# A change to a kernel

A Trainium2 kernel in raw Bass for eight cores. Each change is traced through the code before it is run; then its result is given, and at the end why.

## The inputs

The reference program's inputs, by name, type and shape, before any split over the cores:

~~~text
L0_attn_hidden_states: float32 [4, 4096, 1024]
L0_attn_Wqkv_kernel: float32 [1024, 3072]
L0_attn_Wqkv_bias: float32 [3072]
L0_attn_Wo_kernel: float32 [1024, 1024]
L0_attn_Wo_bias: float32 [1024]
L0_attn_rope_cache: float32 [256, 32, 2]
L0_ffn_W_r: float32 [1024, 1024]
L0_ffn_W_k: float32 [1024, 1024]
L0_ffn_W_v: float32 [1024, 1024]
L0_ffn_mu_r: float32 [1024]
L0_ffn_mu_k: float32 [1024]
~~~

## The kernel

This version passes the check below. Parts that the changes do not touch are left out, as marked.

~~~python
import numpy as np
import ml_dtypes
import concourse.bass as bass
import concourse.mybir as mybir
from concourse.bass_utils import run_bass_kernel_spmd
from contextlib import ExitStack
F32 = mybir.dt.float32
F16 = mybir.dt.float16
BF16 = mybir.dt.bfloat16
AF = mybir.ActivationFunctionType
ALU = mybir.AluOpType
AX = mybir.AxisListType
AP = bass.AP
NH, HD, DM = 16, 64, 1024
# ... lines 15 to 23 stand in the diff
XPAR = {1: 0, 3: 1}
def units_of_ffn():
    order, kind_no = {}, {}
    for st in GROUPS:
        n, kn = 0, {"k": 0, "r": 0, "v": 0}
# ... lines 29 to 36 left out
        for kind in "krv":
# ... lines 38 to 41 left out
for _key, _n in UN.items():
    ORDER_KIND[_key[0]][_n] = (_key[1], UK[_key])
# ... lines 44 to 51 stand in the diff
    count, at = [0] * 8, {}
    for ph, t in plan:
# ... lines 54 to 63 stand in the diff
        u += [("k", 0), ("k", 1)]
# ... lines 65 to 73 stand in the diff
    return u
U2, EA, EO = {}, {}, {}
U2_LIST = []
for _t in range(STEPS):
    for _u in units_of_step(_t):
        if _u is not None:
# ... lines 80 to 82 left out
            if _u[0] in "bo":
                EO[key] = len(EO) + 1
# ... lines 85 to 91 stand in the diff
SLOT_V2, SLOT_O2 = SLOT_K, SLOT_R
SLOTS = {1: dict(k=SLOT_K, r=SLOT_R, v=SLOT_V), 3: dict(k=SLOT_K2, r=SLOT_Q2, v=SLOT_V)}
def build_nc():
    nc = bass.Bass("TRN2", target_bir_lowering=False)
    dt = nc.dram_tensor
    x0_d = dt("x0", [NT * 128, DM], F32, kind="ExternalInput").ap()
    wqkv_d = dt("wqkv", [DM, 3 * DM], F32, kind="ExternalInput").ap()
    wqkvb_d = dt("wqkvb", [1, 3 * DM], F32, kind="ExternalInput").ap()
    bvt_d = dt("bvt", [128, 8], F32, kind="ExternalInput").ap()
    wo_d = dt("wo", [DM, DM], F32, kind="ExternalInput").ap()
    wob_d = dt("wob", [1, DM], F32, kind="ExternalInput").ap()
    wr_d = dt("wr", [DM, DM], F32, kind="ExternalInput").ap()
    wk_d = dt("wk", [DM, DM], F32, kind="ExternalInput").ap()
# ... lines 105 to 121 stand in the diff
    bsel_sb = sb("bsel_sb", [128, 1], F32)
    bns = sb("bns", [128, 2, 12], F32)
# ... lines 124 to 126 left out
    knq = sb("knq", [128, NT + 1, 2], F32)
    nall = sb("nall", [128, 128, 2], F32)
    kq = sb("kq", [128, NT + 1, 2], F32)
    cb = sb("cb", [128, NT], F32)
# ... lines 131 to 134 left out
    ffn, att = {}, {}
    FFN_TILES = [("lnf", [128, 2, 8, 272], F16), ("d_fm", [128, 8, 256], F16),
                 ("xk1", [128, 8, 512], F16), ("xr1", [128, 8, 512], F16),
                 ("kf1", [128, 8, 512], F16), ("xk0", [128, 8, 512], F16), ("xr0", [128, 8, 512], F16),
# ... lines 139 to 150 stand in the diff
    with ExitStack() as s2:
        for n, s, d in ATT_TILES:
            att[n] = s2.enter_context(nc.sbuf_tensor(n, s, d))
    pj = st.enter_context(nc.psum_tensor("pj", [128, 2, 512], F32))
    pv = st.enter_context(nc.psum_tensor("pv", [128, 2, 512], F32))
    sc = st.enter_context(nc.psum_tensor("sc", [128, 2, 1024], F32))
    def bank(st_, n):
        b = (n + (2 if st_ == 3 else 0)) % 8
        if b < 2:
            return pj[:, b, :]
# ... lines 161 to 174 stand in the diff
    xrb = [ffn["xr0"], ffn["xr1"]]
    kfb = [ffn["kf0"], ffn["kf1"]]
    lnf, d_fm, th, t_sb = ffn["lnf"], ffn["d_fm"], ffn["th"], ffn["t_sb"]
    def gpsimd_program(g):
# ... lines 179 to 182 left out
        def weights(sl, src, cols, sem, lo=0, n=DM):
            g.dma_start(w_sb[:, sl, :, lo:lo + n],
                        AP(src.tensor, cols + lo, [[src.shape[1], 128], [128 * src.shape[1], 8], [1, n]])
                        ).then_inc(S[sem], 16)
        def rstd(n):
            s = n % 4
            g.wait_ge(S["stt"], n + 1)
# ... lines 190 to 195 stand in the diff
        g.wait_ge(S["pre"], 1)
# ... lines 197 to 201 left out
        for n in range(2, 4):
            rstd(n)
# ... lines 204 to 222 stand in the diff
            step(g.tensor_scalar(cbt[:, 0:1], kq[:, a, 0:1], kq[:, b, 0:1], kq[:, c, 0:1], ALU.max, ALU.max))
            g.wait_ge(S["pl"], own[0])
            step(g.tensor_tensor(cbt[:, 1:2], cbt[:, 0:1], kq[:, i + 1, 1:2], ALU.mult))
            g.wait_ge(S["pl"], own[0])
# ... lines 227 to 262 stand in the diff
            y.wait_ge(S["ap"], LN[stg, t] + 1)
            if p >= 2:
                y.wait_ge(S[f"mxr_{stg}"], p - 1)
                y.wait_ge(S[f"pc_{stg}"], p)
            y.dma_start(lnf[:, p % 2, :, o:o + 128], ln_tm[:, LN[stg, t] % 2, :], transpose=True
                        ).then_inc(S[tp_of((stg, t))[0]], 16)
        def ffn_store(stg, t):
# ... lines 270 to 362 stand in the diff
                        y.wait_ge(S["tk"], 16 * NT)
# ... lines 364 to 387 stand in the diff
                    u = UK[stg, "k", g, j]
# ... lines 389 to 400 left out
            elif kind == "r":
                for i in range(len(GROUPS[stg][g])):
                    for js in range(2):
                        a.wait_ge(S[f"mr_{stg}"], UK[stg, "r", g, (i, js)] + 1)
                        if g >= 1 and i == 0 and js == 0:
                            m = len(GROUPS[stg][g - 1]) - 1
                            a.wait_ge(S[f"ev_{stg}"], UK[stg, "v", g - 1, (m, 1)] + 1)
# ... lines 408 to 419 stand in the diff
                    a.wait_ge(S["score"], p + 1)
                    if n == 0:
                        a.wait_ge(S["cb"], i)
# ... lines 423 to 428 left out
                if u is not None and u[0] in "kqv":
# ... lines 430 to 438 left out
                    elif name == "q":
                        if t >= 2:
                            a.wait_ge(S["rq"], t - 1)
                            a.wait_ge(S["sqq"], t - 1)
                        dst = att["q_tm"][:, 512 * js:512 * (js + 1)]
# ... lines 444 to 463 stand in the diff
        own[0] += 1
        return inst.then_inc(S["dve"], 1)
    def stats(v, key):
# ... lines 467 to 476 stand in the diff
        v.wait_ge(S["dve"], own[0])
        v.bn_aggr(mv[:, n % 4, 0:2], bns[:, n % 2, :]).then_inc(S["stt"], 1)
    def apply(v, key):
        n = LN[key]
        x = xtile(2, 1) if key[1] == "H" else xtile(*key)
        v.wait_ge(S["rs"], n + 1)
        if n >= 2:
            sem, val = tp_of(LN_LIST[n - 2])
            v.wait_ge(S[sem], val)
        v.tensor_scalar(ln_tm[:, n % 2, :], x, mv[:, n % 4, 0:1], mv[:, n % 4, 3:4], ALU.subtract, ALU.mult
                        ).then_inc(S["ap"], 1)
    def mix_delta(v, stg, p):
        g, tl, o = PAIRS[stg][p]
        b = p % 2
        col = AP(lnf, b * 8 * 272 + 15, [[2 * 8 * 272, 128], [272, 8], [1, 1]])
        end = AP(lnf, (1 - b) * 8 * 272 + 271, [[2 * 8 * 272, 128], [272, 8], [1, 1]])
        for t in tl:
            sem, val = tp_of((stg, t))
            v.wait_ge(S[sem], val)
        if stg == 1 and p == 0:
            v.memset(col, 0.0).then_inc(S["pc_1"], 1)
        elif stg == 3 and p == 0:
            v.wait_ge(S["hc"], 1)
            v.tensor_copy(col, AP(hcol, 0, [[8, 128], [1, 8], [1, 1]])).then_inc(S["pc_3"], 1)
        elif tl[0] == FIRST:
            v.wait_ge(S["cst"], 64)
            v.tensor_scalar(col, end, bsel_sb[:, 0:1], None, ALU.mult).then_inc(S[f"pc_{stg}"], 1)
        else:
            v.tensor_copy(col, end).then_inc(S[f"pc_{stg}"], 1)
        v.wait_ge(S[f"pc_{stg}"], p + 1)
        step(v.tensor_tensor(d_fm[:, :, :], lnf[:, b, :, 16:272], lnf[:, b, :, 15:271], ALU.subtract))
    def mix_part(v, stg, p, which, lo, hi):
        g, tl, o = PAIRS[stg][p]
        b = p % 2
        dst = (xkb if which == "k" else xrb)[(g + XPAR[stg]) % 2]
        moff = 8 if which == "k" else 0
        if lo == 0:
            v.wait_ge(S["dve"], own[0])
            if g >= 2:
                last = 7 if which == "k" else (len(GROUPS[stg][g - 2]) - 1, 1)
                v.wait_ge(S[f"m{which}_{stg}"], UK[stg, which, g - 2, last] + 1)
        for c in range(lo, hi):
            inst = v.scalar_tensor_tensor(dst[:, c, o:o + 256], d_fm[:, c, :], negmu[:, moff + c:moff + c + 1],
                                          lnf[:, b, c, 16:272], ALU.mult, ALU.add)
        if hi == 8:
            inst.then_inc(S[f"mx{which}_{stg}"], 1)
    def mix(v, stg, p):
        mix_delta(v, stg, p)
        mix_part(v, stg, p, "k", 0, 8)
        mix_part(v, stg, p, "r", 0, 8)
    def norm_pair(v, stg, a, b):
        stats(v, (stg, a))
        stats(v, (stg, b))
        apply(v, (stg, a))
        apply(v, (stg, b))
    def v_block(v, stg, g):
# ... lines 533 to 538 left out
        before = None
        for i in range(n):
            for js in range(2):
# ... lines 542 to 549 left out
                if before is not None:
# ... lines 551 to 559 stand in the diff
        v.wait_ge(S["cst"], 64)
# ... lines 561 to 563 left out
        step(v.tensor_copy(rt[:, 1, :, 32:64], AP(t_sb, 224, [[1024, 128], [64, 3], [1, 32]])))
        mix(v, 1, 0)
# ... lines 566 to 586 stand in the diff
            edge = AP(att["probs"], (p % 4) * 768, [[4 * 768, 128], [512, 2], [128, 2], [1, 128]])
# ... lines 588 to 609 left out
            step(v.tensor_tensor(halves(att["t2"]), swapped(src),
                                 AP(rt, 192 + par * 64, [[384, 128], [0, 16], [32, 2], [1, 32]]), ALU.mult))
# ... lines 612 to 615 left out
            v.tensor_tensor(att["k_tm"][:, :], att["k_tm"][:, :], att["bqk"][:, DM:2 * DM], ALU.add
                            ).then_inc(S["kb"], 1)
# ... lines 618 to 627 left out
            v.tensor_tensor(att["q_tm"][:, :], att["q_tm"][:, :], att["bqk"][:, 0:DM], ALU.add
                            ).then_inc(S["qb"], 1)
# ... lines 630 to 636 left out
            v.tensor_tensor(AP(att["qrot"], 0, [[2 * DM, 128], [256, 8], [192, 2], [1, 64]]),
                            heads(att["t1"], 0), heads(att["t2"], 0), ALU.add).then_inc(S["rq"], 1)
        def max_norm(src, dst, sem, ready, val):
            v.wait_ge(S[ready], val)
            step(v.tensor_reduce(nrm[:, :], src[:, :].rearrange("p (h d) -> p h d", h=NH), AX.X, ALU.add))
            v.wait_ge(S["dve"], own[0])
            v.tensor_reduce(dst, nrm[:, :], AX.X, ALU.max).then_inc(S[sem], 1)
        def spread_norms(t):
            v.wait_ge(S["nr"], 16 * (t + 1))
# ... lines 646 to 668 stand in the diff
            if attended(i - 1):
# ... lines 670 to 683 left out
            if t == 18:
# ... lines 685 to 691 stand in the diff
                k_rope_b(t)
            if t == 18:
# ... lines 694 to 735 stand in the diff
                apply(v, (2, "H"))
            if t == 7:
                sem, val = tp_of((2, "H"))
                v.wait_ge(S[sem], val)
# ... lines 740 to 755 stand in the diff
            kind, g = b[0], int(b[1:])
            tl = GROUPS[stg][g]
# ... lines 758 to 763 stand in the diff
                if kind == "k" and first:
                    t.wait_ge(S[f"mxk_{stg}"], PAIRS_TO[stg][g])
                if kind == "r" and first:
                    t.wait_ge(S[f"mxr_{stg}"], PAIRS_TO[stg][g])
                if kind == "v" and first:
                    t.wait_ge(S[f"sq_{stg}"], 4 * (g + 1))
                if g == 0 and stg == 1 and kind == "k" and s in (0, 4):
                    t.wait_ge(S["wk0" if s == 0 else "wk1"], 16)
                if g == 0 and stg == 1 and kind == "r" and s in ((0, 0), (0, 1)):
                    t.wait_ge(S["wr0" if s == (0, 0) else "wr1"], 16)
# ... lines 774 to 780 stand in the diff
                elif stg == 3:
# ... lines 782 to 788 stand in the diff
                        last = t.matmul(ps[:, 0:n], w_sb[:, W["k"], c, 128 * s:128 * (s + 1)], xkb[xp][:, c, 0:n],
                                        start=(c == 0), stop=(c == 7))
                    else:
                        i, js = s
# ... lines 793 to 797 left out
    def tensor_program(t):
        ffn_pe(t, 1)
        def scores(i, n):
            p = 8 * (i - 1) + n
            if n == 0:
                t.wait_ge(S["tk"], 16 * min(i + 2, NT))
                t.wait_ge(S["tq"], 16 * i)
            if p >= 2:
# ... lines 806 to 812 stand in the diff
            q = p // 2
            t.wait_ge(S["gate"], p + 1)
            if n == 0:
                t.wait_ge(S["ea"], EA[min(i + 1, LAST), "v", 1])
# ... lines 817 to 825 left out
            last.then_inc(S["pvd"], 1)
        def unit(s, name, js):
# ... lines 828 to 844 stand in the diff
                t.wait_ge(S["eo"], EO[U2_LIST[u - 2]])
            else:
                t.wait_ge(S["ea"], EA[U2_LIST[u - 2]])
            ps = pj[:, u % 2, :]
            for c in range(8):
                cols = slice(512 * js, 512 * (js + 1))
                if name == "b":
# ... lines 852 to 859 stand in the diff
                                    start=(c == 0), stop=(c == 7))
            last.then_inc(S["mu"], 1)
# ... lines 862 to 872 stand in the diff
    with nc.Block() as block:
# ... lines 874 to 890 left out
def host_prep(inputs):
# ... lines 892 to 894 left out
    wo = np.ascontiguousarray(inputs["L0_attn_Wo_kernel"], dtype=np.float32)
    wob = np.ascontiguousarray(inputs["L0_attn_Wo_bias"], dtype=np.float32)
    rope = np.ascontiguousarray(inputs["L0_attn_rope_cache"], dtype=np.float32)
    wr = np.ascontiguousarray(inputs["L0_ffn_W_r"], dtype=np.float32).T.copy()
    wk = np.ascontiguousarray(inputs["L0_ffn_W_k"], dtype=np.float32).T.copy()
    wv = np.ascontiguousarray(inputs["L0_ffn_W_v"], dtype=np.float32).T.copy()
# ... lines 901 to 908 left out
    mu = np.concatenate([mu_r.reshape(8, 128).T, mu_k.reshape(8, 128).T], axis=1).copy()
# ... lines 910 to 916 left out
    last = np.concatenate([gA, np.zeros_like(gC)], axis=1)
    in_maps = []
    for core in range(8):
# ... lines 920 to 929 left out
        gates = np.stack([interior, g1, g2], axis=1).astype(ml_dtypes.bfloat16)
        bsel = np.full((128, 1), float(h), np.float32)
        p1 = 1 if h == 1 else 0
        cs = np.stack([np.stack([cos[0], cos[1], cos[p1]], axis=1),
# ... lines 934 to 940 stand in the diff
    global _NC_CACHE
# ... lines 942 to 950 left out
~~~

## The check

Each version is built for the chip and then run in the instruction-level simulator with its race detector on. The run must end, and the outputs must be finite and agree with the reference within bounds. A version can fail by a data race, a semaphore race, a deadlock, NaN or inf, wrong values, a read of memory that it has not written, or a refusal by the build. The simulator fills memory that was never written with NaN and refuses most reads of bytes that still belong to an earlier tile.

## Change 1, to the kernel above

~~~diff
--- before.py
+++ after.py
@@ -15,9 +15,9 @@
 NT = 18
 FIRST, LAST = 2, 17
 GROUPS = {1: [[0, 1], [2, 3, 4, 5], [6, 7, 8, 9], [10, 11, 12, 13], [14, 15, 16, 17]],
-          3: [[2, 3, 4, 5], [6, 7, 8, 9], [10, 11, 12, 13], [14, 15, 16, 17]]}
+          3: [[2, 3], [4, 5, 6, 7], [8, 9, 10, 11], [12, 13, 14, 15], [16, 17]]}
 BLOCKS = {1: ["k0", "r0", "k1", "v0", "r1", "v1", "k2", "r2", "v2", "k3", "r3", "v3", "k4", "r4", "v4"],
-          3: ["k0", "r0", "v0", "k1", "r1", "v1", "k2", "r2", "v2", "k3", "r3", "v3"]}
+          3: ["k0", "r0", "v0", "k1", "r1", "v1", "k2", "r2", "v2", "k3", "r3", "v3", "k4", "r4", "v4"]}
 PAIRS = {st: [(g, tl[2 * i:2 * i + 2], 256 * i) for g, tl in enumerate(GROUPS[st]) for i in range(len(tl) // 2)]
          for st in GROUPS}
 PAIRS_TO = {st: [sum(1 for p in PAIRS[st] if p[0] <= g) for g in range(len(GROUPS[st]))] for st in GROUPS}
@@ -44,8 +44,12 @@
 LN_LIST = [(1, t) for t in range(NT)] + [(2, t) for t in range(8)] + [(2, "H")] + [(2, t) for t in range(8, NT)]
 LN_LIST += [(3, t) for t in range(FIRST, LAST + 1)]
 LN = {key: n for n, key in enumerate(LN_LIST)}
+PE_TRANSPOSED = 6
 def tp_of(key):
-    return f"tp{LN[key] % 2}", 16 * (LN[key] // 2 + 1)
+    n = LN[key]
+    if n < PE_TRANSPOSED:
+        return "tev", n + 1
+    return f"tp{n % 2}", 16 * ((n - PE_TRANSPOSED) // 2 + 1)
 def slot(ph, t):
     return t % 8 if ph == 1 else (t + 2) % 8
 def slot_counts(plan):
@@ -54,10 +58,16 @@
         count[slot(ph, t)] += 16
         at[ph, t] = count[slot(ph, t)]
     return at
-LD = slot_counts([(1, t) for t in range(NT)] + [(2, t) for t in range(NT)] + [(3, t) for t in range(FIRST, LAST + 1)])
-STO = slot_counts([(1, t) for t in range(NT)] + [(2, t) for t in range(FIRST, LAST + 1)]
-                  + [(3, t) for t in range(FIRST, LAST + 1)])
-STEPS = 21
+BY_POOL = [(2, t) for t in range(NT)] + [(3, t) for t in range(FIRST, FIRST + 8)]
+LD = slot_counts([(1, t) for t in range(NT)] + [(3, t) for t in range(FIRST + 8, LAST + 1)])
+LD.update(slot_counts(BY_POOL))
+STO = slot_counts([(1, t) for t in range(NT)] + [(3, t) for t in range(FIRST, LAST + 1)])
+STO.update(slot_counts([(2, t) for t in range(FIRST, LAST + 1)]))
+def ld_sem(ph, t):
+    return f"{'ldg' if (ph, t) in BY_POOL else 'ld'}{slot(ph, t)}"
+def sto_sem(ph, t):
+    return f"{'stg' if ph == 2 else 'sto'}{slot(ph, t)}"
+STEPS = 22
 def units_of_step(t):
     u = []
     if t < NT:
@@ -65,9 +75,9 @@
         if t >= 1:
             u += [("q", 0), ("q", 1)]
         u += [("v", 0), ("v", 1)]
-    if t == 2:
+    if t == 4:
         u += [("b", 0), ("b", 1)]
-    if 1 <= t - 3 <= LAST:
+    if 1 <= t - 4 <= LAST:
         while len(u) < 6:
             u.append(None)
         u += [("o", 0), ("o", 1)]
@@ -85,7 +95,7 @@
             else:
                 EA[key] = len(EA) + 1
 def kv_slot(t):
-    return 4 if t == 1 else t % 4
+    return 5 if t == 1 else t % 5
 def window(i):
     return [0, 1, 2] if i == 1 else [i - 1, i, i + 1 if i < LAST else 1]
 SLOT_R, SLOT_K, SLOT_V, SLOT_Q2, SLOT_K2 = 0, 1, 2, 3, 4
@@ -105,17 +115,19 @@
     wv_d = dt("wv", [DM, DM], F32, kind="ExternalInput").ap()
     mu_d = dt("mu", [128, 16], F32, kind="ExternalInput").ap()
     cs_d = dt("cs", [128, 2, 3, 64], F32, kind="ExternalInput").ap()
+    ident_d = dt("identx", [128, 128], F16, kind="ExternalInput").ap()
     gates_d = dt("gates", [128, 3, 256], BF16, kind="ExternalInput").ap()
     bsel_d = dt("bsel", [128, 1], F32, kind="ExternalInput").ap()
     out_d = dt("out", [16 * 128, DM], F32, kind="ExternalOutput").ap()
     xscr = dt("xscr", [NT * 128, DM], F32).ap()
-    boscr = dt("boscr", [1, DM], F32).ap()
     nscr = dt("nscr", [NT + 1, 256], F32).ap()
     st = ExitStack()
     sb = lambda n, s, d: st.enter_context(nc.sbuf_tensor(n, s, d))
     xs_sb = sb("xs_sb", [128, 8, DM], F32)
     w_sb = sb("w_sb", [128, 5, 8, DM], F16)
     ln_tm = sb("ln_tm", [128, 2, DM], F16)
+    ident = sb("ident", [128, 128], F16)
+    row0 = sb("row0", [128, 128], F16)
     gates_sb = sb("gates_sb", [128, 3, 256], BF16)
     mu_sb = sb("mu_sb", [128, 16], F32)
     negmu = sb("negmu", [128, 16], F32)
@@ -139,12 +151,12 @@
                  ("kf0", [128, 8, 512], F16), ("th", [128, 4, DM], F32), ("t_sb", [128, 2, 512], F32)]
     ATT_TILES = [("ln2fm", [128, 2, 8, 128], F16), ("k_tm", [128, DM], F16), ("q_tm", [128, DM], F16),
                  ("krot", [128, DM], F16), ("qrot", [128, 2 * DM], F16), ("t1", [128, DM], F16),
-                 ("t2", [128, DM], F16), ("sqk", [128, DM], BF16), ("sqq", [128, DM], BF16),
+                 ("t2", [128, DM], F16), ("sqn", [128, DM], BF16), ("bo16", [128, DM], F16),
                  ("bqk", [128, 2 * DM], F16), ("hfm", [128, 8, 128], F16), ("padA", [128, 256], F16),
-                 ("kT", [128, 5, 8, 128], F16), ("vaug", [128, 5, NH * 65], F16),
-                 ("qT", [128, 3, 16, 128], F16), ("probs", [128, 4, 768], BF16),
+                 ("kT", [128, 6, 8, 128], F16), ("vaug", [128, 6, NH * 65], F16),
+                 ("qT", [128, 4, 16, 128], F16), ("probs", [128, 4, 768], BF16),
                  ("attn_tm", [128, 2, DM], F16), ("attnfm", [128, 2, 8, 128], F16),
-                 ("bo_row", [1, DM], F32), ("bo_in", [1, DM], F32), ("bvt_sb", [128, 8], F16)]
+                 ("bo_in", [1, DM], F32), ("bvt_sb", [128, 8], F16)]
     with ExitStack() as s1:
         for n, s, d in FFN_TILES:
             ffn[n] = s1.enter_context(nc.sbuf_tensor(n, s, d))
@@ -161,14 +173,13 @@
         if b < 4:
             return pv[:, b - 2, :]
         return sc[:, (b - 4) // 2, 512 * (b % 2):512 * (b % 2) + 512]
-    names = ["cst", "wk0", "wk1", "wr0", "wr1", "wv", "wq", "wka", "wva", "wo", "w3k", "w3r", "gb", "gc", "bs",
+    names = ["cst", "idn", "wk0", "wk1", "wr0", "wr1", "wv", "wq", "wka", "wva", "wo", "w3k", "w3r", "gb", "gc", "tpe", "tev",
              "tp0", "tp1", "stt", "rs", "ap", "dve", "pl", "pre", "hc"]
-    names += [f"{n}{i}" for n in ("ld", "sto") for i in range(8)]
+    names += [f"{n}{i}" for n in ("ld", "sto", "ldg", "stg") for i in range(8)]
     for stg in (1, 3):
         names += [f"{n}_{stg}" for n in ("pc", "mxk", "mxr", "mk", "mr", "mv", "ek", "er", "sq", "ev", "rd")]
-    names += ["mu", "ea", "eo", "kb", "qb", "rk", "rq", "sqk", "sqq", "kn", "qn", "nw", "nr", "kq", "cb", "zero",
+    names += ["mu", "ea", "eo", "kb", "qb", "rk", "rq", "sqk", "sqq", "one", "kn", "qn", "nw", "nr", "kq", "cb", "zero",
               "tk", "tq", "ta", "score", "exp", "gate", "pvd", "nm"]
-    names += [f"xb{i}" for i in range(4)]
     S = {n: st.enter_context(nc.semaphore(n)) for n in names}
     xtile = lambda ph, t: xs_sb[:, slot(ph, t), :]
     xkb = [ffn["xk0"], ffn["xk1"]]
@@ -190,6 +201,12 @@
             step(g.tensor_scalar(mv[:, s, 2:3], mv[:, s, 1:2], 1e-5, None, ALU.add))
             g.wait_ge(S["pl"], own[0])
             g.tensor_tensor(mv[:, s, 3:4], mv[:, s, 2:3], consts[:, 0:1], ALU.pow).then_inc(S["rs"], 1)
+        def chunk(sl, src, cols, c, sem):
+            g.dma_start(w_sb[:, sl, c, :], AP(src.tensor, c * 128 * src.shape[1] + cols, [[src.shape[1], 128], [1, DM]])
+                        ).then_inc(S[sem], 16)
+        def load(ph, t):
+            src = xscr[t * 128:(t + 1) * 128, :]
+            g.dma_start(xtile(ph, t), src).then_inc(S[ld_sem(ph, t)], 16)
         g.wait_ge(S["ld0"], 16)
         g.wait_ge(S["ld1"], 16)
         weights(SLOT_K, wk_d, 0, "wk0", 0, 512)
@@ -204,19 +221,36 @@
         weights(SLOT_V, wv_d, 0, "wv")
         for n in range(4, 6):
             rstd(n)
-        weights(SLOT_K2, wqkv_d, DM, "wka")
-        weights(SLOT_Q2, wqkv_d, 0, "wq")
-        for n in range(6, LN[2, 2]):
-            rstd(n)
+        done = 0
+        for gr in (2, 3, 4):
+            for t in GROUPS[1][gr]:
+                rstd(LN[1, t])
+            g.wait_ge(S["pc_1"], PAIRS_TO[1][gr])
+            upto = {2: 5, 3: 10, 4: 16}[gr]
+            for c in range(done, upto):
+                if c < 8:
+                    chunk(SLOT_K2, wqkv_d, DM, c, "wka")
+                else:
+                    chunk(SLOT_Q2, wqkv_d, 0, c - 8, "wq")
+            done = upto
+        for t in range(4):
+            g.wait_ge(S[sto_sem(1, t + 10)], STO[1, t + 10])
+            g.wait_ge(S[sto_sem(1, t)], STO[1, t])
+            load(2, t)
+        for t in range(2):
+            rstd(LN[2, t])
+        g.wait_ge(S["mxr_1"], len(PAIRS[1]))
+        g.dma_start(att["bqk"][:, :], AP(wqkvb_d.tensor, 0, [[0, 128], [1, 2 * DM]])).then_inc(S["gb"], 16)
         g.wait_ge(S["mk_1"], UK[1, "k", "all"])
         weights(SLOT_V2, wqkv_d, 2 * DM, "wva")
-        g.wait_ge(S["mxr_1"], len(PAIRS[1]))
         g.wait_ge(S["mr_1"], UK[1, "r", "all"])
-        weights(SLOT_O2, wo_d, 0, "wo")
-        g.dma_start(att["bqk"][:, :], AP(wqkvb_d.tensor, 0, [[0, 128], [1, 2 * DM]])).then_inc(S["gb"], 16)
         g.wait_ge(S["rd_1"], UK[1, "v", "all"])
         g.dma_start(att["bo_in"][:, :], wob_d).then_inc(S["gc"], 16)
         g.dma_start(att["bvt_sb"][:, :], bvt_d).then_inc(S["gc"], 16)
+        for t in range(4, 8):
+            g.wait_ge(S[sto_sem(1, t + 10)], STO[1, t + 10])
+            g.wait_ge(S[sto_sem(1, t)], STO[1, t])
+            load(2, t)
         def stabiliser(i):
             a, b, c = window(i)
             g.wait_ge(S["kq"], i + 2)
@@ -227,36 +261,69 @@
             step(g.tensor_tensor(cbt[:, 0:1], cbt[:, 1:2], consts[:, 1:2], ALU.pow))
             g.wait_ge(S["pl"], own[0])
             g.tensor_scalar(cb[:, i:i + 1], cbt[:, 0:1], -0.125, None, ALU.mult).then_inc(S["cb"], 1)
+        def w3_chunk(c):
+            if c < 8:
+                chunk(SLOT_K2, wk_d, 0, c, "w3k")
+            else:
+                chunk(SLOT_Q2, wr_d, 0, c - 8, "w3r")
         for t in range(STEPS):
             if t >= 1 and t + 1 < NT:
                 rstd(LN[2, t + 1])
+            if FIRST <= t - 5 <= LAST:
+                j = t - 5
+                g.wait_ge(S["eo"], EO[t - 1, "o", 1])
+                g.dma_start(xscr[j * 128:(j + 1) * 128, :], xtile(2, j)).then_inc(S[sto_sem(2, j)], 16)
+            if t < 4:
+                for c in (2 * t, 2 * t + 1):
+                    chunk(SLOT_O2, wo_d, 0, c, "wo")
+            if t == 4:
+                g.wait_ge(S["ap"], LN[2, 0] + 1)
+                load(2, 8)
+            if t == 18:
+                for u in (2, 3):
+                    rstd(LN[3, u])
+            if t == 19:
+                for u in (4, 5):
+                    rstd(LN[3, u])
+            if 1 <= t - 2 <= LAST:
+                stabiliser(t - 2)
+            if 10 <= t + 3 < NT:
+                g.wait_ge(S[sto_sem(2, t - 5)], STO[2, t - 5])
+                load(2, t + 3)
+            if t >= 15:
+                g.wait_ge(S[sto_sem(2, t - 5)], STO[2, t - 5])
+                g.wait_ge(S[sto_sem(2, t - 13)], STO[2, t - 13])
+                load(3, t - 13)
             if t == 6:
                 rstd(LN[2, "H"])
-            if 1 <= t - 2 <= LAST:
-                j = t - 2
-                if j == 1:
-                    g.wait_ge(S["bs"], 16)
-                g.wait_ge(S["ap"], LN[2, j] + 1)
-                g.dma_start(xtile(2, j), AP(boscr.tensor, 0, [[0, 128], [1, DM]]), accum_op=ALU.add
-                            ).then_inc(S[f"xb{j % 4}"], 16)
-            if t == 18:
-                for u in range(2, 6):
-                    rstd(LN[3, u])
-            if 1 <= t - 1 <= LAST:
-                stabiliser(t - 1)
+                g.wait_ge(S["ap"], LN[2, "H"] + 1)
+                load(2, 9)
             if t == LAST:
-                g.wait_ge(S["mu"], U2[LAST, "k", 1] + 1)
-                weights(SLOT_K2, wk_d, 0, "w3k")
                 g.wait_ge(S["mu"], U2[LAST, "q", 1] + 1)
-                weights(SLOT_Q2, wr_d, 0, "w3r")
+                for c in range(2):
+                    w3_chunk(c)
+            if t in (18, 19, 20):
+                for m in range(4):
+                    g.wait_ge(S["score"], 8 * (t - 4) + 2 * m + 2)
+                    w3_chunk(2 + 4 * (t - 18) + m)
+            if t == 21:
+                for c in (14, 15):
+                    w3_chunk(c)
+        g.wait_ge(S["eo"], EO[21, "o", 1])
+        g.dma_start(xscr[LAST * 128:(LAST + 1) * 128, :], xtile(2, LAST)).then_inc(S[sto_sem(2, LAST)], 16)
+        g.wait_ge(S[sto_sem(2, LAST)], STO[2, LAST])
+        g.wait_ge(S[sto_sem(2, 9)], STO[2, 9])
+        load(3, 9)
         for u in range(6, LAST + 1):
             rstd(LN[3, u])
-        for sn in ("wk0", "wk1", "wr0", "wr1", "wv", "wq", "wka", "wva", "wo", "w3k", "w3r"):
+        for sn in ("wk0", "wk1", "wr0", "wr1", "wv", "wva"):
             g.wait_ge(S[sn], 16)
+        for sn in ("wq", "wka", "wo", "w3k", "w3r"):
+            g.wait_ge(S[sn], 128)
     def sync_program(y):
         def load(ph, t):
             src = x0_d if ph == 1 else xscr
-            y.dma_start(xtile(ph, t), src[t * 128:(t + 1) * 128, :]).then_inc(S[f"ld{slot(ph, t)}"], 16)
+            y.dma_start(xtile(ph, t), src[t * 128:(t + 1) * 128, :]).then_inc(S[ld_sem(ph, t)], 16)
         def ffn_transpose(stg, t):
             p = next(i for i, pr in enumerate(PAIRS[stg]) if t in pr[1])
             o = 16 + 128 * PAIRS[stg][p][1].index(t)
@@ -270,93 +337,71 @@
             g = next(i for i, tl in enumerate(GROUPS[stg]) if t in tl)
             y.wait_ge(S[f"rd_{stg}"], UK[stg, "v", g, (GROUPS[stg][g].index(t), 1)] + 1)
             dst = xscr[t * 128:(t + 1) * 128, :] if stg == 1 else out_d[(t - FIRST) * 128:(t - FIRST + 1) * 128, :]
-            y.dma_start(dst, xtile(stg, t)).then_inc(S[f"sto{slot(stg, t)}"], 16)
-        def load_after_store(ph, t, ph_old, t_old):
-            y.wait_ge(S[f"sto{slot(ph_old, t_old)}"], STO[ph_old, t_old])
-            if ph > 1 and (ph - 1, t) in STO:
-                y.wait_ge(S[f"sto{slot(ph - 1, t)}"], STO[ph - 1, t])
+            y.dma_start(dst, xtile(stg, t)).then_inc(S[sto_sem(stg, t)], 16)
+        def load_after_store(ph, t):
+            y.wait_ge(S[sto_sem(ph, t - 8)], STO[ph, t - 8])
+            if ph == 3:
+                y.wait_ge(S[sto_sem(2, t)], STO[2, t])
             load(ph, t)
-        for t in range(8):
-            load(1, t)
-        for t in range(6):
-            ffn_transpose(1, t)
-        for g in range(len(GROUPS[1])):
-            for t in GROUPS[1][g]:
-                ffn_store(1, t)
-            for t in GROUPS[1][g]:
-                if t + 8 < NT:
-                    load_after_store(1, t + 8, 1, t)
-            if g + 2 < len(GROUPS[1]):
-                for t in GROUPS[1][g + 2]:
-                    ffn_transpose(1, t)
-            if g == 3:
-                for t in range(4):
-                    load_after_store(2, t, 1, t + 10)
-                for t in range(2):
-                    y.wait_ge(S["ap"], LN[2, t] + 1)
-                    if t == 0:
-                        y.wait_ge(S["mxr_1"], len(PAIRS[1]))
-                    y.dma_start(att["ln2fm"][:, t % 2, :, :], ln_tm[:, LN[2, t] % 2, :], transpose=True
-                                ).then_inc(S[tp_of((2, t))[0]], 16)
-            if g == 4:
-                for t in range(4, 8):
-                    load_after_store(2, t, 1, t + 10)
+        def ffn_sync(stg):
+            for g in range(len(GROUPS[stg])):
+                for t in GROUPS[stg][g]:
+                    ffn_store(stg, t)
+                for t in GROUPS[stg][g]:
+                    if t + 8 <= LAST:
+                        load_after_store(stg, t + 8)
+                if g + 2 < len(GROUPS[stg]):
+                    for t in GROUPS[stg][g + 2]:
+                        ffn_transpose(stg, t)
+                if stg == 1 and g == 3:
+                    for t in range(2):
+                        y.wait_ge(S["ap"], LN[2, t] + 1)
+                        if t == 0:
+                            y.wait_ge(S["mxr_1"], len(PAIRS[1]))
+                        y.dma_start(att["ln2fm"][:, t % 2, :, :], ln_tm[:, LN[2, t] % 2, :], transpose=True
+                                    ).then_inc(S[tp_of((2, t))[0]], 16)
+        ffn_sync(1)
         for t in range(STEPS):
+            if 1 <= t <= NT + 1:
+                y.wait_ge(S["nw"], 16 * t)
+                if t >= 2:
+                    y.wait_ge(S["kq"], t - 1)
+                y.dma_start(nall[:, :, :], AP(nscr.tensor, 256 * (t - 1), [[0, 128], [2, 128], [1, 2]])
+                            ).then_inc(S["nr"], 16)
             if t >= 1 and t + 1 < NT:
                 y.wait_ge(S["ap"], LN[2, t + 1] + 1)
                 y.wait_ge(S["mu"], U2[t - 1, "v", 1] + 1)
                 y.dma_start(att["ln2fm"][:, (t + 1) % 2, :, :], ln_tm[:, LN[2, t + 1] % 2, :], transpose=True
                             ).then_inc(S[tp_of((2, t + 1))[0]], 16)
-            if FIRST <= t - 4 <= LAST:
-                j = t - 4
-                y.wait_ge(S["eo"], EO[t - 1, "o", 1])
-                y.dma_start(xscr[j * 128:(j + 1) * 128, :], xtile(2, j)).then_inc(S[f"sto{slot(2, j)}"], 16)
-            if 1 <= t - 3 <= LAST:
-                i = t - 3
+            if 1 <= t - 4 <= LAST:
+                i = t - 4
                 y.wait_ge(S["nm"], 4 * i)
                 if i >= 3:
-                    y.wait_ge(S["mu"], U2[i + 1, "o", 1] + 1)
+                    y.wait_ge(S["mu"], U2[i + 2, "o", 1] + 1)
                 y.dma_start(att["attnfm"][:, i % 2, :, :], att["attn_tm"][:, i % 2, :], transpose=True
                             ).then_inc(S["ta"], 16)
-            if t == 3:
-                y.wait_ge(S["eo"], EO[2, "b", 1])
-                y.dma_start(boscr[:, :], att["bo_row"][:, :]).then_inc(S["bs"], 16)
             if t < NT:
                 y.wait_ge(S["rk"], t + 1)
-                if t >= 4:
-                    y.wait_ge(S["score"], 8 * (t - 3))
+                if t >= 5:
+                    y.wait_ge(S["score"], 8 * (t - 4))
                 if t == 0:
                     y.wait_ge(S["mu"], 1)
                 y.dma_start(att["kT"][:, kv_slot(t), :, :], att["krot"][:, :], transpose=True).then_inc(S["tk"], 16)
+            if 1 <= t < NT:
+                y.wait_ge(S["rq"], t)
+                if t >= 5:
+                    y.wait_ge(S["score"], 8 * (t - 4))
+                y.dma_start(att["qT"][:, t % 4, :, :], att["qrot"][:, :], transpose=True).then_inc(S["tq"], 16)
             if t <= NT:
                 y.wait_ge(S["kn"], min(t + 1, NT))
                 if t >= 2:
                     y.wait_ge(S["qn"], t - 1)
                 y.dma_start(nscr[t:t + 1, :].rearrange("a (p b) -> (a p) b", b=2), knq[:, t, :]
                             ).then_inc(S["nw"], 16)
-                y.wait_ge(S["nw"], 16 * (t + 1))
-                if t >= 1:
-                    y.wait_ge(S["kq"], t)
-                y.dma_start(nall[:, :, :], AP(nscr.tensor, 256 * t, [[0, 128], [2, 128], [1, 2]])
-                            ).then_inc(S["nr"], 16)
-            if 1 <= t < NT:
-                y.wait_ge(S["rq"], t)
-                if t >= 4:
-                    y.wait_ge(S["score"], 8 * (t - 3))
-                y.dma_start(att["qT"][:, t % 3, :, :], att["qrot"][:, :], transpose=True).then_inc(S["tq"], 16)
             if t == 6:
                 y.wait_ge(S["ap"], LN[2, "H"] + 1)
                 y.dma_start(att["hfm"][:, :, :], ln_tm[:, LN[2, "H"] % 2, :], transpose=True
                             ).then_inc(S[tp_of((2, "H"))[0]], 16)
-                y.wait_ge(S["ap"], LN[2, "H"] + 1)
-                load(2, 9)
-            if t == 4:
-                y.wait_ge(S["ap"], LN[2, 0] + 1)
-                load(2, 8)
-            if 10 <= t + 4 < NT:
-                load_after_store(2, t + 4, 2, t - 4)
-            if t >= 14:
-                load_after_store(3, t - 12, 2, t - 4)
             if t in (18, 19):
                 for u in ((2, 3) if t == 18 else (4, 5)):
                     if u == 2:
@@ -364,24 +409,29 @@
                         y.wait_ge(S["tq"], 16 * (NT - 1))
                         y.wait_ge(S["mu"], U2[LAST, "v", 1] + 1)
                     ffn_transpose(3, u)
-        y.wait_ge(S["eo"], EO[20, "o", 1])
-        y.dma_start(xscr[LAST * 128:(LAST + 1) * 128, :], xtile(2, LAST)).then_inc(S[f"sto{slot(2, LAST)}"], 16)
-        load_after_store(3, 9, 2, LAST)
-        for g in range(4):
-            if g + 1 < 4:
-                for t in GROUPS[3][g + 1]:
-                    ffn_transpose(3, t)
-            for t in GROUPS[3][g]:
-                ffn_store(3, t)
-            for t in GROUPS[3][g]:
-                if t + 8 <= LAST:
-                    load_after_store(3, t + 8, 3, t)
+        for t in (6, 7):
+            ffn_transpose(3, t)
+        ffn_sync(3)
         for t in range(LAST - 7, LAST + 1):
-            y.wait_ge(S[f"sto{slot(3, t)}"], STO[3, t])
+            y.wait_ge(S[sto_sem(3, t)], STO[3, t])
+    def transposed(a, t):
+        p = t // 2
+        a.wait_ge(S["tpe"], t + 1)
+        if p == 2:
+            a.wait_ge(S["mxr_1"], 1)
+            a.wait_ge(S["pc_1"], 2)
+        a.activation(lnf[:, p % 2, :, 16 + 128 * (t % 2):144 + 128 * (t % 2)],
+                     sc[:, t % 2, :].rearrange("p (c n) -> p c n", c=8), AF.Copy).then_inc(S["tev"], 1)
     def ffn_act(a, stg):
         for b in BLOCKS[stg]:
             kind, g = b[0], int(b[1:])
             n = 128 * len(GROUPS[stg][g])
+            if stg == 1 and b == "k0":
+                for t in range(4):
+                    transposed(a, t)
+            if stg == 1 and b == "r0":
+                for t in range(4, PE_TRANSPOSED):
+                    transposed(a, t)
             if kind == "k":
                 kf = kfb[g % 2]
                 for j in range(8):
@@ -408,12 +458,21 @@
                         a.activation(th[:, i, 512 * js:512 * (js + 1)], bank(stg, UN[stg, "r", g, (i, js)]),
                                      AF.Tanh, scale=0.5).then_inc(S[f"er_{stg}"], 1)
     def scalar_program(a):
+        def load(t):
+            a.dma_start(xtile(1, t), x0_d[t * 128:(t + 1) * 128, :]).then_inc(S[ld_sem(1, t)], 16)
+        load(0)
+        load(1)
+        a.dma_start(ident[:, :], ident_d).then_inc(S["idn"], 16)
+        load(2)
+        load(3)
         for o, i in ((mu_sb[:, :], mu_d), (bsel_sb[:, :], bsel_d), (gates_sb[:, :, :], gates_d)):
             a.dma_start(o, i).then_inc(S["cst"], 16)
         a.dma_start(t_sb[:, 0, 0:384], cs_d.rearrange("p a b d -> p (a b d)")).then_inc(S["cst"], 16)
+        for t in range(4, 8):
+            load(t)
         ffn_act(a, 1)
         for t in range(STEPS):
-            i = t - 2
+            i = t - 3
             for n in range(8):
                 if 1 <= i <= LAST:
                     p = 8 * (i - 1) + n
@@ -444,20 +503,19 @@
                     else:
                         if t == 0:
                             a.wait_ge(S["zero"], 1)
-                        if t >= 4:
-                            a.wait_ge(S["pvd"], 8 * (t - 3))
-                        dst = AP(att["vaug"], kv_slot(t) * NH * 65 + 65 * 8 * js, [[5 * NH * 65, 128], [65, 8], [1, 64]])
+                        if t >= 5:
+                            a.wait_ge(S["pvd"], 8 * (t - 4))
+                        dst = AP(att["vaug"], kv_slot(t) * NH * 65 + 65 * 8 * js, [[6 * NH * 65, 128], [65, 8], [1, 64]])
                     a.activation(dst, src, AF.Copy).then_inc(S["ea"], 1)
                 if n == 3 and t < NT:
                     a.wait_ge(S["kb"], t + 1)
-                    if t >= 1:
-                        a.wait_ge(S["kn"], t)
-                    a.activation(att["sqk"][:, :], att["k_tm"][:, :], AF.Square).then_inc(S["sqk"], 1)
+                    if t >= 2:
+                        a.wait_ge(S["qn"], t - 1)
+                    a.activation(att["sqn"][:, :], att["k_tm"][:, :], AF.Square).then_inc(S["sqk"], 1)
                 if n == 5 and 1 <= t < NT:
                     a.wait_ge(S["qb"], t)
-                    if t >= 2:
-                        a.wait_ge(S["qn"], t - 1)
-                    a.activation(att["sqq"][:, :], att["q_tm"][:, :], AF.Square).then_inc(S["sqq"], 1)
+                    a.wait_ge(S["kn"], t + 1)
+                    a.activation(att["sqn"][:, :], att["q_tm"][:, :], AF.Square).then_inc(S["sqq"], 1)
         ffn_act(a, 3)
     own = [0]
     def step(inst):
@@ -467,10 +525,10 @@
         n = LN[key]
         ph, t = key
         if t == "H":
-            v.wait_ge(S["eo"], EO[4, "o", 1])
+            v.wait_ge(S["eo"], EO[5, "o", 1])
             x = xtile(2, 1)
         else:
-            v.wait_ge(S[f"ld{slot(ph, t)}"], LD[ph, t])
+            v.wait_ge(S[ld_sem(ph, t)], LD[ph, t])
             x = xtile(ph, t)
         for h in range(2):
             step(v.bn_stats(bns[:, n % 2, 6 * h:6 * h + 6], x[:, 512 * h:512 * (h + 1)]))
@@ -551,9 +609,24 @@
                     residual(*before)
                 before = (i, js)
         residual(*before)
+    def ffn_groups(v, stg):
+        G = GROUPS[stg]
+        for g in range(len(G)):
+            v_block(v, stg, g)
+            if g + 2 < len(G):
+                tl = G[g + 2]
+                for i in range(0, len(tl), 2):
+                    norm_pair(v, stg, tl[i], tl[i + 1])
+                for i in range(len(tl) // 2):
+                    mix(v, stg, PAIRS_TO[stg][g + 1] + i)
+            if stg == 1 and g == 3:
+                norm_pair(v, 2, 0, 1)
     def vector_program(v):
         v.memset(consts[:, 0:1], -0.5)
         v.memset(knq[:, :, :], 0.0)
+        v.memset(row0[:, :], 0.0).then_inc(S["one"], 1)
+        v.wait_ge(S["one"], 1)
+        v.memset(row0[0:1, :], 1.0)
         v.memset(consts[:, 1:2], 0.5).then_inc(S["pre"], 1)
         norm_pair(v, 1, 0, 1)
         norm_pair(v, 1, 2, 3)
@@ -566,21 +639,12 @@
         norm_pair(v, 1, 4, 5)
         mix(v, 1, 1)
         mix(v, 1, 2)
-        for g in range(len(GROUPS[1])):
-            v_block(v, 1, g)
-            if g + 2 < len(GROUPS[1]):
-                tl = GROUPS[1][g + 2]
-                p = PAIRS_TO[1][g + 1]
-                norm_pair(v, 1, tl[0], tl[1])
-                norm_pair(v, 1, tl[2], tl[3])
-                mix(v, 1, p)
-                mix(v, 1, p + 1)
-            if g == 3:
-                norm_pair(v, 2, 0, 1)
+        ffn_groups(v, 1)
         v.wait_ge(S["mr_1"], UK[1, "r", "all"])
         v.wait_ge(S["mk_1"], UK[1, "k", "all"])
         v.memset(att["qrot"][:, :], 0.0)
-        v.memset(AP(att["vaug"], 64, [[5 * NH * 65, 128], [65, 5 * NH], [1, 1]]), 1.0).then_inc(S["zero"], 1)
+        v.memset(att["bo16"][:, :], 0.0)
+        v.memset(AP(att["vaug"], 64, [[6 * NH * 65, 128], [65, 6 * NH], [1, 1]]), 1.0).then_inc(S["zero"], 1)
         def gate(i, n):
             p = 8 * (i - 1) + n
             gi = 1 if i == FIRST else (2 if i == LAST else 0)
@@ -646,23 +710,20 @@
             v.tensor_reduce(kq[:, t, :], nall[:, :, :].rearrange("p k b -> p b k"), AX.X, ALU.max
                             ).then_inc(S["kq"], 1)
         def out_half(t, js):
-            if t == 2:
+            h = slice(512 * js, 512 * (js + 1))
+            if t == 4:
                 v.wait_ge(S["gc"], 32)
                 v.wait_ge(S["mu"], U2[t, "b", js] + 1)
-                h = slice(512 * js, 512 * (js + 1))
-                v.tensor_tensor(att["bo_row"][:, h], pj[0:1, U2[t, "b", js] % 2, :], att["bo_in"][:, h], ALU.add
+                v.tensor_tensor(att["bo16"][0:1, h], pj[0:1, U2[t, "b", js] % 2, :], att["bo_in"][:, h], ALU.add
                                 ).then_inc(S["eo"], 1)
-            elif 1 <= t - 3 <= LAST:
-                j = t - 3
-                x = xtile(2, j)[:, 512 * js:512 * (js + 1)]
+            elif 1 <= t - 4 <= LAST:
+                x = xtile(2, t - 4)[:, h]
                 v.wait_ge(S["mu"], U2[t, "o", js] + 1)
-                if js == 0:
-                    v.wait_ge(S[f"xb{j % 4}"], 16 * ((j - 1) // 4 + 1))
                 v.tensor_tensor(x, pj[:, U2[t, "o", js] % 2, :], x, ALU.add).then_inc(S["eo"], 1)
         def attended(i):
             return 1 <= i <= LAST
         for t in range(STEPS):
-            i = t - 2
+            i = t - 3
             out_half(t - 1, 1)
             if attended(i):
                 gate(i, 0)
@@ -685,7 +746,10 @@
                 stats(v, (3, 2))
                 stats(v, (3, 3))
             if t == 19:
-                mix_delta(v, 3, 0)
+                stats(v, (3, 4))
+                stats(v, (3, 5))
+            if t == 20:
+                mix_part(v, 3, 0, "r", 0, 4)
             if attended(i):
                 gate(i, 3)
             if t < NT:
@@ -694,42 +758,40 @@
                 apply(v, (3, 2))
                 apply(v, (3, 3))
             if t == 19:
-                mix_part(v, 3, 0, "k", 0, 4)
+                mix_delta(v, 3, 0)
+            if t == 20:
+                mix_part(v, 3, 0, "r", 4, 8)
             if attended(i):
                 gate(i, 4)
                 norm(i, 0)
             if t < NT:
-                max_norm(att["sqk"], knq[:, t, 0:1], "kn", "sqk", t + 1)
+                max_norm(att["sqn"], knq[:, t, 0:1], "kn", "sqk", t + 1)
             if 1 <= t < NT:
                 q_bias(t)
-            if t == 18:
-                stats(v, (3, 4))
             if t == 19:
-                mix_part(v, 3, 0, "k", 4, 8)
+                apply(v, (3, 4))
+                apply(v, (3, 5))
             if attended(i):
                 gate(i, 5)
+            if 1 <= t <= NT + 1:
+                spread_norms(t - 1)
             if 1 <= t < NT:
                 q_rope_a(t)
-            if t == 18:
-                stats(v, (3, 5))
             if t == 19:
-                mix_part(v, 3, 0, "r", 0, 4)
+                mix_part(v, 3, 0, "k", 0, 4)
+            if t == 20:
+                mix_delta(v, 3, 1)
             if attended(i):
                 gate(i, 6)
                 norm(i, 1)
             if 1 <= t < NT:
                 q_rope_b(t)
-            if t == 18:
-                apply(v, (3, 4))
-                apply(v, (3, 5))
             if t == 19:
-                mix_part(v, 3, 0, "r", 4, 8)
+                mix_part(v, 3, 0, "k", 4, 8)
             if attended(i):
                 gate(i, 7)
-            if t <= NT:
-                spread_norms(t)
             if 1 <= t < NT:
-                max_norm(att["sqq"], knq[:, t + 1, 1:2], "qn", "sqq", t)
+                max_norm(att["sqn"], knq[:, t + 1, 1:2], "qn", "sqq", t)
             out_half(t, 0)
             if t == 6:
                 stats(v, (2, "H"))
@@ -740,16 +802,22 @@
                 v.tensor_scalar(AP(hcol, 0, [[8, 128], [1, 8], [1, 1]]),
                                 AP(att["hfm"], 127, [[8 * 128, 128], [128, 8], [1, 1]]),
                                 bsel_sb[:, 0:1], None, ALU.mult).then_inc(S["hc"], 1)
-        out_half(20, 1)
-        mix(v, 3, 1)
-        for g in range(4):
-            if g + 1 < 4:
-                tl = GROUPS[3][g + 1]
-                norm_pair(v, 3, tl[0], tl[1])
-                norm_pair(v, 3, tl[2], tl[3])
-                mix(v, 3, 2 * g + 2)
-                mix(v, 3, 2 * g + 3)
-            v_block(v, 3, g)
+        out_half(21, 1)
+        mix_part(v, 3, 1, "k", 0, 8)
+        norm_pair(v, 3, 6, 7)
+        mix_part(v, 3, 1, "r", 0, 8)
+        mix(v, 3, 2)
+        ffn_groups(v, 3)
+    def transpose(t, i):
+        t.wait_ge(S["ap"], i + 1)
+        if i == 0:
+            t.wait_ge(S["idn"], 16)
+        if i >= 2:
+            t.wait_ge(S["tev"], i - 1)
+        for c in range(8):
+            last = t.matmul(sc[:, i % 2, 128 * c:128 * (c + 1)], ln_tm[:, i % 2, 128 * c:128 * (c + 1)], ident[:, :],
+                            start=True, stop=True)
+        last.then_inc(S["tpe"], 1)
     def ffn_pe(t, stg):
         W = SLOTS[stg]
         for b in BLOCKS[stg]:
@@ -758,6 +826,13 @@
             n = 128 * len(tl)
             xp = (g + XPAR[stg]) % 2
             subs = range(8) if kind == "k" else [(i, js) for i in range(len(tl)) for js in range(2)]
+            if stg == 1 and b == "k0":
+                for i in range(4):
+                    transpose(t, i)
+            if stg == 1 and b == "r0":
+                t.wait_ge(S["ek_1"], 8)
+                for i in range(4, PE_TRANSPOSED):
+                    transpose(t, i)
             for s in subs:
                 u = UN[stg, kind, g, s]
                 first = s in (0, (0, 0))
@@ -774,7 +849,11 @@
                 if g == 0 and stg == 1 and kind == "v" and first:
                     t.wait_ge(S["wv"], 16)
                 if g == 0 and stg == 3 and kind in "kr" and first:
-                    t.wait_ge(S["w3k" if kind == "k" else "w3r"], 16)
+                    t.wait_ge(S["w3k" if kind == "k" else "w3r"], 128)
+                if stg == 1 and 4 <= u < 8:
+                    t.wait_ge(S["tev"], 4)
+                if stg == 1 and 12 <= u < 16:
+                    t.wait_ge(S["tev"], PE_TRANSPOSED)
                 if u >= 8:
                     kind8, no8 = ORDER_KIND[stg][u - 8]
                     t.wait_ge(S[f"e{kind8}_{stg}"], no8 + 1)
@@ -782,7 +861,7 @@
                     t.wait_ge(S["exp"], 8 * LAST)
                     t.wait_ge(S["nm"], 4 * LAST)
                     if u >= 6:
-                        t.wait_ge(S["eo"], EO[20, "o", u - 6])
+                        t.wait_ge(S["eo"], EO[21, "o", u - 6])
                 ps = bank(stg, u)
                 for c in range(8):
                     if kind == "k":
@@ -806,7 +885,7 @@
                 t.wait_ge(S["exp"], p - 1)
             for ci, w in enumerate(window(i)):
                 last = t.matmul(sc[:, p % 2, 256 * ci:256 * (ci + 1)], att["kT"][:, kv_slot(w), n, :],
-                                att["qT"][:, i % 3, 2 * n:2 * n + 2, :], start=True, stop=True)
+                                att["qT"][:, i % 4, 2 * n:2 * n + 2, :], start=True, stop=True)
             last.then_inc(S["score"], 1)
         def values(i, n):
             p = 8 * (i - 1) + n
@@ -828,17 +907,19 @@
             key = (s, name, js)
             u = U2[key]
             if s == 0 and js == 0:
-                t.wait_ge(S["wka" if name == "k" else "wva"], 16)
+                t.wait_ge(S["wka" if name == "k" else "wva"], 128 if name == "k" else 16)
             if s == 1 and name == "q" and js == 0:
-                t.wait_ge(S["wq"], 16)
+                t.wait_ge(S["wq"], 128)
             if name == "k" and js == 0:
                 sem, val = tp_of((2, s))
                 t.wait_ge(S[sem], val)
             if name == "b" and js == 0:
-                t.wait_ge(S["wo"], 16)
+                t.wait_ge(S["wo"], 128)
                 t.wait_ge(S["gc"], 32)
             if name == "o" and js == 0:
-                t.wait_ge(S["ta"], 16 * (s - 3))
+                t.wait_ge(S["ta"], 16 * (s - 4))
+                if s == 5:
+                    t.wait_ge(S["eo"], EO[4, "b", 1])
             if u < 2:
                 t.wait_ge(S["ev_1"], UK[1, "v", "all"])
             elif U2_LIST[u - 2][1] in "bo":
@@ -852,8 +933,10 @@
                     last = t.matmul(ps[0:1, :], att["bvt_sb"][:, c:c + 1], w_sb[:, SLOT_O2, c, cols],
                                     start=(c == 0), stop=(c == 7))
                 elif name == "o":
-                    last = t.matmul(ps, att["attnfm"][:, (s - 3) % 2, c, :], w_sb[:, SLOT_O2, c, cols],
-                                    start=(c == 0), stop=(c == 7))
+                    if c == 0:
+                        t.matmul(ps, row0[:, :], att["bo16"][:, cols], start=True, stop=False)
+                    last = t.matmul(ps, att["attnfm"][:, (s - 4) % 2, c, :], w_sb[:, SLOT_O2, c, cols],
+                                    start=False, stop=(c == 7))
                 else:
                     sl = {"k": SLOT_K2, "q": SLOT_Q2, "v": SLOT_V2}[name]
                     last = t.matmul(ps, att["ln2fm"][:, s % 2, c, :], w_sb[:, sl, c, cols],
@@ -862,11 +945,11 @@
         for s in range(STEPS):
             un = units_of_step(s)
             for n in range(8):
-                if 1 <= s - 2 <= LAST:
-                    scores(s - 2, n)
+                if 1 <= s - 3 <= LAST:
+                    scores(s - 3, n)
                 if n < len(un) and un[n] is not None:
                     unit(s, *un[n])
-                p = 8 * (s - 3) + n - 2
+                p = 8 * (s - 4) + n - 2
                 if 0 <= p < 8 * LAST:
                     values(p // 8 + 1, p % 8)
         ffn_pe(t, 3)
@@ -934,7 +1017,7 @@
                        np.stack([sin[0], sin[1], sin[p1]], axis=1)], axis=1).copy()
         in_maps.append(dict(
             x0=xs, wqkv=wqkv_p, wqkvb=wqkvb_p, bvt=bvt, wo=wo, wob=wob[None, :].copy(),
-            wr=wr, wk=wk, wv=wv, mu=mu, cs=cs, gates=np.ascontiguousarray(gates), bsel=bsel))
+            wr=wr, wk=wk, wv=wv, mu=mu, cs=cs, identx=np.eye(128, dtype=np.float16), gates=np.ascontiguousarray(gates), bsel=bsel))
     return in_maps
 _NC_CACHE = None
 def kernel(**inputs):
~~~

### Trace

1. Hunks in order.
- Stage 3 gets five groups, [2,3] first.
- `tp_of` uses `tev` for the first six norms.
- Load and store semaphores split into `ld/ldg` and `sto/stg`. STEPS is 22, "b" moves to step 4, "o" to t-4, and `kv_slot` goes mod 5.
- `boscr` goes; `ident` and `row0` come.
- ATT_TILES: `sqk`/`sqq` become `sqn`/`bo16`, `kT` and `vaug` get 6 slots, `qT` 4, and `bo_row` goes.
- Pool: weights in chunks, phase 2 loads and stores, `w3_chunk`.
- Sync: `ffn_sync`, and norm traffic moved.
- ACT: first loads, and copies of PE transposes.
- DVE: `bo16`, `row0`, and stage 3 mixes spread over steps 19 and 20.
- PE: transposes through `sc`, and a bias matmul from `bo16`.

2. Space. ATT in bytes: 4096+2048·3+4096+2048·2+2048+2048+4096+2048+512 = 29184 up to `kT`. Then 12288+12480+16384+6144+4096+4096+4096+16 = 59600, giving 88784. The printed persistent tiles are 32768+81920+4096+512+1536+about 1630, about 122460. The sum is about 211240 against about 212,800. `mv`, `rt`, `nrm` and other small tiles stand in left-out lines. `rt` holds 384 elements, 768 or 1536 bytes. It fits by this count, narrowly.

3. PE transposes. `sc[:, i % 2, 128c...]` covers banks 4 to 7. Transposes 0 to 3 precede k0. Units 4 to 7 wait `tev` 4. Transposes 4 and 5 wait `ek_1` 8, and units 12 to 15 wait `tev` 6. Transpose i waits `tev` i-1, so ACT has left that half. The ACT copy for p=2 waits `mxr_1` 1 and `pc_1` 2, so `lnf[0]` and its column 271 have been read. A matmul of fp16 against the identity gives the transpose in fp32. Banks are never shared between engines at the same time here.

4. `tp_of` counts. n=5 gives tev 6, n=6 tp0 16, n=7 tp1 16, n=8 tp0 32. `ffn_sync` transposes groups 2 onward, tiles 6 and up, so the counts agree. H is n=26, transposed after tile 7 (n=25) at step 6, and tile 8 follows at step 7.

5. Pool loads. (2,0) takes slot 2 after store (1,10), slot 2. (2,8) takes slot 2 after `ap` of (2,0). (2,9) takes slot 3 after `ap` of H. Step 7 loads (2,10) into slot 4 after `stg` of (2,2). Step 15 loads (3,2) into slot 4 after (2,10). Step 21 loads (3,8) into slot 2 after (2,16). The tail loads (3,9) after (2,17). For xscr tiles 8 and 9, the waits on `STO[1,16]` = 48 and `STO[1,17]` include them. Nothing is missing.

6. Does `bqk`, now loaded before the `mr_1` wait, overwrite `xr1` while r3 reads it? Pool has already waited for stores of tiles 10 to 13. Those wait `rd_1` of group 3, so v3 and with it r3 are finished on PE. Closed by `g.wait_ge(S[sto_sem(1, t + 10)], STO[1, t + 10])`.

7. Chunks. `wka` and `wq` take 8·16 = 128 each, and all waits use 128. `wo` is loaded in steps 0 to 3 after `mr_1` all. w3 chunks number 2+12+2 = 16. The wait at t=18 is score 114 to 120, i=15, which PE issues at s=18. Stabiliser(17) at Pool step 19 needs `kq` 19, given by `spread_norms(18)` in DVE step 19, whose `nr` is issued by Sync at step 19 after `nw` 304. ACT needs it at step 20. No cycle appears.

8. `kT` tile t replaces t-5 (tile 6 apart, since tile 1 keeps slot 5), last used by i=t-4, and `score` 8(t-4) closes it; `qT` mod 4 has the same bound. `sqn` alternates by `qn` t-1 and `kn` t+1.

9. Aliasing. FFN and ATT tiles share one base, since each stack is closed. FFN offsets: lnf 0, d_fm 8704, xk1 12800, xr1 20992, kf1 29184, xk0 37376, xr0 45568, kf0 53760, th 61952, t_sb 78336. ATT offsets: sqn 18432, bo16 20480 to 22528, bqk 22528, hfm 26624, kT 29184, vaug 41472, qT 53952. The `vaug` memset now reaches 192 bytes into `kf0`. DVE has finished v_block(4), which needs the v4 matmuls done, so that is safe.

10. Return to stage 3. Sync's transposes at 18 wait `tk`, `tq`, `mu` and earlier `kn`/`qn`, so `ln2fm`, `k_tm`, `q_tm`, `krot` and `qrot` are dead. What of `bo16`, which PE reads to the end? Its last readers are `t.matmul(ps, row0[:, :], att["bo16"][:, cols], start=True, stop=False)` at steps 20 and 21 (tiles 16 and 17).

11. Group 0 of stage 3 uses index (0+1)%2 = 1, thus `xk1` and `xr1`, with o=0 and 512 bytes per c at stride 1024. `mix_part(v, 3, 0, "k", ...)` at step 19 ends with c=7 at 12800+7168 = 19968 to 20480, just short of `bo16`. `mix_part(v, 3, 0, "r", 0, 4)` at step 20 writes c=0 at 20992 to 21504 and c=1 at 22016 to 22528. Both lie inside `bo16`: columns 256 to 511 and 768 to 1023, partition 0 included.

12. Does a wait hold this write until the "o" matmuls end? With g=0, `mix_part` waits only on `dve`. Step 21's units cannot have run: they need `ta` 272, after `nm` of i=17, whose norms stand later in DVE steps 20 and 21. They therefore read the overwritten rows on every schedule.

13. Is it a race at step 20? PE's "o" unit stands at n=6. At n=5 PE ran values p=8·16+3, which waits `gate` p+1, and gate(17,3) follows the r part on DVE. So that read too comes after the write. The step 19 reads precede it, as `out_half(19, 1)` waited on `mu`. The accesses are ordered, in the wrong order.

14. Effect. `row0` picks partition 0 of `bo16`, so tiles 16 and 17 get a mixed normalised activation of order one in place of the output bias, in half their columns. These are finite fp16 values. The tiles then pass to stage 3 and the output.

15. Weighing. The one certain fault is the loss of `bo16` at step 20, ordered by semaphores, hence finite wrong outputs. A race report is the second possibility, if the detector does not credit DVE order ahead of the gate increment; the narrow space total is third. The forecast is wrong values in the last two tiles.

Verdict before the run: it gives wrong values (chance of passing: 7 in 100).

### Result

The version read memory that it had not written, or went out of bounds.

~~~text
RuntimeError: Attempt to read data for sbuf tensor bo16 (id: 45) accessed memory that's potentially conflicting with
  - xr1 (line 162, 
~~~

## Trying a fix

Steps 11 to 13 of the trace found this fault: the message, cut after `xr1 (line 162,`, reports a read of `bo16` conflicting with `xr1`. The repair keeps `bo16` outside early stage 3 writes and `kT` above byte 28672; exchanging it with `bo_in`, last read at step 4, costs no space.

~~~diff
--- before.py
+++ after.py
@@ -152,10 +152,10 @@
     ATT_TILES = [("ln2fm", [128, 2, 8, 128], F16), ("k_tm", [128, DM], F16), ("q_tm", [128, DM], F16),
                  ("krot", [128, DM], F16), ("qrot", [128, 2 * DM], F16), ("t1", [128, DM], F16),
-                 ("t2", [128, DM], F16), ("sqn", [128, DM], BF16), ("bo16", [128, DM], F16),
+                 ("t2", [128, DM], F16), ("sqn", [128, DM], BF16), ("bo_in", [1, DM], F32),
                  ("bqk", [128, 2 * DM], F16), ("hfm", [128, 8, 128], F16), ("padA", [128, 256], F16),
                  ("kT", [128, 6, 8, 128], F16), ("vaug", [128, 6, NH * 65], F16),
                  ("qT", [128, 4, 16, 128], F16), ("probs", [128, 4, 768], BF16),
                  ("attn_tm", [128, 2, DM], F16), ("attnfm", [128, 2, 8, 128], F16),
-                 ("bo_in", [1, DM], F32), ("bvt_sb", [128, 8], F16)]
+                 ("bo16", [128, DM], F16), ("bvt_sb", [128, 8], F16)]
     with ExitStack() as s1:
         for n, s, d in FFN_TILES:
~~~

The total stays 88784 bytes. `bo_in` takes 20480 to 24576, `bqk` ends at 28672, `kT` starts at 31232, and `bo16` takes 86720 to 88768, past the FFN end at 82432. The step 20 writes then meet only `bo_in` and `bqk`, whose last readers are earlier on DVE. The tiles from `bqk` to `attnfm` move by 2048 bytes, so `probs` now touches `t_sb`; existing waits order that. A fault later in stage 3 may still have been hidden. Chance of passing: 82 in 100.

The patched version passed the check.

The run confirms that moving `bo16` removes the refused read; the patched version was not run on a chip. The patch cures the fault and gives up no overlap or part of the change. Another repair is to move group 0's r mix behind `out_half(21, 1)`, at the cost of its spread over step 20; `mix_delta(v, 3, 1)`, which overwrites the `d_fm` that this mix reads, would have to follow it there. "The step 20 writes then meet only `bo_in` and `bqk`" holds for `xr1` alone: `mix_delta(v, 3, 1)` also writes `d_fm` and an `lnf` column, over dead tiles. The last read of `bo_in` is `out_half(4, 1)`, which DVE calls at the head of step 5, not at step 4; that is still long before step 20. The lines that write `t_sb` in `v_block` are left out, so the order of `probs` against it rests on the passing run rather than on printed code.

## Why change 1 failed

The check's text gives the rule: most reads of bytes that still belong to an earlier tile are refused. Semaphores that order the write before the read do not lift it.

Before the change no late reader lay there. `sqq` held the place that `bo16` took, and the output bias reached the tiles through `boscr` and a Pool DMA with `accum_op=ALU.add`.

A chip would be harmed too: by the code's own order the bias row is overwritten before it is read (not run).

The trace in hindsight. Steps 10 to 13 reached the cause, and their offsets, chunk ranges and semaphore values stand on a recount. Step 15 went wrong: "The one certain fault is the loss of `bo16` at step 20, ordered by semaphores, hence finite wrong outputs."

It assumed that the simulator would let PE read the overwritten bytes and carry on to the comparison. `bo16` and `xr1` are separate `nc.sbuf_tensor` allocations over the same bytes, and `xr1` was the last one written there. So the first overlapping read stops the run before any value is compared.

Step 14's account of mixed activations entering tiles 16 and 17 describes a chip (not run), not this check's result. Step 15 also kept a race as the second possibility, although step 13 had already ordered the accesses; it left out the refused read altogether. The narrow space total of step 2 did no harm: the patched version has the same total and passed.

To carry over. When a tile in a region aliased by a second set of tiles is added, moved or read later, or a write through another name comes earlier, compute both byte ranges and check each read against the writes through the other name. If such a write to the same bytes falls between the tile's own last write there and the read, forecast for most reads this simulator's refusal of the read rather than wrong values.
